# Layer norm, ReLU-feature linear attention and top-1 mixture of experts

A Trainium2 kernel in Tile, and a series of changes to it. Each change is traced through the code, then its result is given.

The kernel keeps `x` in four SBUF chunks, normalises each chunk, stores the normalised rows in the DRAM tile `xd`, and transposes them to feed the router and the value, key and query projections. `routing` gives every token a slot in 39 expert tiles of 128 rows by one-hot matmuls, and empty slots get index 4096 for the read of `xd` and rows from 4096 up for the write of `yd`. A loop of 19 steps pipelines the attention of the 16 batches, and the expert units (indirect gather, two matmul layers, indirect scatter) are interleaved with it. `fetch_y` waits on all 39 scatters, and `combine` adds the gated expert output to the attention residual and stores it. Semaphores and slot waits are generated from the tracked accesses of each tile, except for the scatters, which group "rows" leaves unordered among themselves.

## The reference

~~~python
import numpy as np
import jax
import jax.numpy as jnp
def _softmax(x, axis=-1):
    return jax.nn.softmax(x, axis=axis)
def _gelu(x):
    return jax.nn.gelu(x, approximate=True)
def _silu(x):
    return jax.nn.silu(x)
def _sigmoid(x):
    return jax.nn.sigmoid(x)
def _layernorm(x, axis=-1, eps=1e-05):
    m = jnp.mean(x, axis=axis, keepdims=True)
    v = jnp.var(x, axis=axis, keepdims=True)
    return (x - m) / jnp.sqrt(v + eps)
def _scatter_add(tgt, idx, src, axis=0):
    return tgt.at[idx].add(src)
def _segment_sum(src, seg, n):
    return jax.ops.segment_sum(src, seg, n)
kernel_name = 'mk_prb_d1_jaxref_r8_2b400a'
def setup_inputs(seed: int=0):
    np.random.seed(seed)
    _w = jnp.asarray
    def _L0_attn_setup():
        import jax, jax.numpy as jnp
        import numpy as np
        B, S, D, H, F = (4, 1024, 128, 16, 64)
        DK = D // H
        EPS = 1e-06
        def _heads(x, W, b):
            y = jnp.einsum('bsd,de->bse', x, W) + b
            return y.reshape(x.shape[0], x.shape[1], H, DK).transpose(0, 2, 1, 3)
        key = jax.random.key(seed)
        ks = jax.random.split(key, 6)
        scale = 1.0 / np.sqrt(D)
        x = jax.random.normal(ks[0], (B, S, D), dtype=jnp.float32)
        Wq = jax.random.normal(ks[1], (D, D), dtype=jnp.float32) * scale
        Wk = jax.random.normal(ks[2], (D, D), dtype=jnp.float32) * scale
        Wv = jax.random.normal(ks[3], (D, D), dtype=jnp.float32) * scale
        Wo = jax.random.normal(ks[4], (D, D), dtype=jnp.float32) * scale
        rw = jax.random.normal(ks[5], (H, DK, F), dtype=jnp.float32) / np.sqrt(DK)
        zb = jnp.zeros((D,), dtype=jnp.float32)
        return {'x': x, 'Wq': Wq, 'bq': zb, 'Wk': Wk, 'bk': zb, 'Wv': Wv, 'bv': zb, 'Wo': Wo, 'bo': zb, 'rw': rw}
    _L0_attn_in = _L0_attn_setup()
    def _L0_ffn_setup():
        import jax, jax.numpy as jnp
        import numpy as np
        E, H, I = (8, 128, 512)
        B, S = (4, 256)
        key = jax.random.key(seed)
        k0, k1, k2, k3 = jax.random.split(key, 4)
        s = 0.02
        return {'hidden_states': jax.random.normal(k0, (B, S, H), dtype=jnp.float32), 'w1': jax.random.normal(k1, (E, H, I), dtype=jnp.float32) * s, 'b1': jnp.zeros((E, I), dtype=jnp.float32), 'w2': jax.random.normal(k2, (E, I, H), dtype=jnp.float32) * s, 'b2': jnp.zeros((E, H), dtype=jnp.float32), 'wr': jax.random.normal(k3, (H, E), dtype=jnp.float32) * s, 'br': jnp.zeros((E,), dtype=jnp.float32)}
    _L0_ffn_in = _L0_ffn_setup()
    _d = {'L0_attn_x': _L0_attn_in['x'], 'L0_attn_Wq': _L0_attn_in['Wq'], 'L0_attn_bq': _L0_attn_in['bq'], 'L0_attn_Wk': _L0_attn_in['Wk'], 'L0_attn_bk': _L0_attn_in['bk'], 'L0_attn_Wv': _L0_attn_in['Wv'], 'L0_attn_bv': _L0_attn_in['bv'], 'L0_attn_Wo': _L0_attn_in['Wo'], 'L0_attn_bo': _L0_attn_in['bo'], 'L0_attn_rw': _L0_attn_in['rw'], 'L0_ffn_w1': _L0_ffn_in['w1'], 'L0_ffn_b1': _L0_ffn_in['b1'], 'L0_ffn_w2': _L0_ffn_in['w2'], 'L0_ffn_b2': _L0_ffn_in['b2'], 'L0_ffn_wr': _L0_ffn_in['wr'], 'L0_ffn_br': _L0_ffn_in['br']}
    _x0 = _d['L0_attn_x']
    _d['L0_attn_x'] = jax.random.normal(jax.random.fold_in(jax.random.key(seed), 1), (16, 256, 128), dtype=_x0.dtype)
    del _x0
    return _d
def reference(L0_attn_x, L0_attn_Wq, L0_attn_bq, L0_attn_Wk, L0_attn_bk, L0_attn_Wv, L0_attn_bv, L0_attn_Wo, L0_attn_bo, L0_attn_rw, L0_ffn_w1, L0_ffn_b1, L0_ffn_w2, L0_ffn_b2, L0_ffn_wr, L0_ffn_br):
    def _L0_attn_ref(x, Wq, bq, Wk, bk, Wv, bv, Wo, bo, rw):
        import jax, jax.numpy as jnp
        import numpy as np
        B, S, D, H, F = (4, 1024, 128, 16, 64)
        DK = D // H
        EPS = 1e-06
        def _heads(x, W, b):
            y = jnp.einsum('bsd,de->bse', x, W) + b
            return y.reshape(x.shape[0], x.shape[1], H, DK).transpose(0, 2, 1, 3)
        q = _heads(x, Wq, bq)
        k = _heads(x, Wk, bk)
        v = _heads(x, Wv, bv)
        qp = jax.nn.relu(jnp.einsum('bhsd,hdf->bhsf', q, rw)) + EPS
        kp = jax.nn.relu(jnp.einsum('bhsd,hdf->bhsf', k, rw)) + EPS
        kv = jnp.einsum('bhsf,bhsd->bhfd', kp, v)
        qkv = jnp.einsum('bhsf,bhfd->bhsd', qp, kv)
        norm = jnp.einsum('bhsf,bhf->bhs', qp, kp.sum(axis=2))
        out = qkv / (norm[..., None] + EPS)
        out = out.transpose(0, 2, 1, 3).reshape(x.shape[0], x.shape[1], D)
        return jnp.einsum('bsd,de->bse', out, Wo) + bo
    def _L0_ffn_ref(hidden_states, w1, b1, w2, b2, wr, br):
        import jax, jax.numpy as jnp
        import numpy as np
        E, H, I = (8, 128, 512)
        B, S = (4, 256)
        b, s, h = hidden_states.shape
        x = hidden_states.reshape(-1, h)
        logits = x @ wr + br
        probs = jax.nn.softmax(logits, axis=-1)
        top_p, top_i = jax.lax.top_k(probs, 2)
        gate = top_p[:, 0] / (top_p[:, 0] + top_p[:, 1])
        top1 = top_i[:, 0]
        out = jnp.zeros_like(x)
        n_experts = w1.shape[0]
        for e in range(n_experts):
            hmid = jax.nn.gelu(x @ w1[e] + b1[e], approximate=False)
            hout = hmid @ w2[e] + b2[e]
            mask = top1 == e
            out = out + jnp.where(mask[:, None], hout * gate[:, None], 0.0)
        return out.reshape(b, s, h)
    x = L0_attn_x
    xn = _layernorm(x, axis=-1)
    x = x + _L0_attn_ref(xn, L0_attn_Wq, L0_attn_bq, L0_attn_Wk, L0_attn_bk, L0_attn_Wv, L0_attn_bv, L0_attn_Wo, L0_attn_bo, L0_attn_rw) + _L0_ffn_ref(xn, L0_ffn_w1, L0_ffn_b1, L0_ffn_w2, L0_ffn_b2, L0_ffn_wr, L0_ffn_br)
    return x
_drawn_inputs = setup_inputs
def setup_inputs(seed=0):
    import zlib
    import numpy as np
    out = dict(_drawn_inputs(seed))
    spreads = {'L0_attn_bq': (0.0, 0.8),
     'L0_attn_bk': (0.0, 0.8),
     'L0_attn_bv': (0.0, 0.1),
     'L0_attn_bo': (0.0, 0.1),
     'L0_ffn_b1': (0.0, 0.636),
     'L0_ffn_b2': (0.0, 0.1),
     'L0_ffn_br': (0.0, 0.1)}
    factors = {}
    for name, (base, spread) in spreads.items():
        noise = np.random.default_rng([zlib.crc32(name.encode()), seed]).standard_normal(out[name].shape)
        drawn = base * np.exp(spread * noise) if base else spread * noise
        out[name] = jnp.asarray(drawn.astype(out[name].dtype))
    for name, factor in factors.items():
        out[name] = (out[name] * factor).astype(out[name].dtype)
    return out
~~~

## The kernel

This version passes the check below.

~~~python
from contextlib import ExitStack
import concourse.bass as bass
import concourse.tile as tile
from concourse import mybir
from concourse._compat import with_exitstack
from concourse.masks import make_identity, make_upper_triangular
F32 = mybir.dt.float32
I32 = mybir.dt.int32
AF = mybir.ActivationFunctionType
ALU = mybir.AluOpType
AX = mybir.AxisListType
PSUM = bass.MemoryType.PSUM
DRAM = bass.MemoryType.DRAM
P = 128
B, S, D = 16, 256, 128
NTOK = B * S
NT = NTOK // P
H, DK, F = 16, 8, 64
HF = H * F
NPAIR = H // 2
Q = 32
KW = P + 1
E, I = 8, 512
NC = I // P
NSLOT = NT + E - 1
W1O, W2O, B1O, B2O = 0, I, 2 * I, 2 * I + NC
WROW = B2O + D
EPS = 1e-6
LN_EPS = 1e-5
CHUNK_B = 4
NCHUNK = B // CHUNK_B
CT = 2 * CHUNK_B
NONE = NTOK
AHEAD = 3
FFN_FROM, FFN_TO = 4, 15
_COLS = {}
_n = 0
for _k, _w in [
    ("wv", D), ("wr", E), ("bv", D), ("br", E), ("bo", D),
    ("wq", D), ("wk", D), ("bq", 1), ("bk", 1), ("rwf", 2 * P), ("wo", D),
]:
    _COLS[_k] = (_n, _n + _w)
    _n += _w
CW = _n
CW0 = _COLS["bo"][1]
@with_exitstack
def attn_plus_top1_moe(ctx: ExitStack, tc: tile.TileContext, x, cpack, wpack, out):
    nc = tc.nc
    const = ctx.enter_context(tc.tile_pool(name="const", bufs=1))
    route = ctx.enter_context(tc.tile_pool(name="route", bufs=1))
    wpool = ctx.enter_context(tc.tile_pool(name="wpool", bufs=AHEAD + 2))
    xpool = ctx.enter_context(tc.tile_pool(name="xpool", bufs=AHEAD + 2))
    norm = ctx.enter_context(tc.tile_pool(name="norm", bufs=4))
    xnp = ctx.enter_context(tc.tile_pool(name="xnp", bufs=2))
    work = ctx.enter_context(tc.tile_pool(name="work", bufs=2))
    work3 = ctx.enter_context(tc.tile_pool(name="work3", bufs=3))
    dram = ctx.enter_context(tc.tile_pool(name="dram", bufs=1, space=DRAM))
    ps_f = ctx.enter_context(tc.tile_pool(name="ps_f", bufs=4, space=PSUM))
    ps_sm = ctx.enter_context(tc.tile_pool(name="ps_sm", bufs=3, space=PSUM))
    ps_h = ctx.enter_context(tc.tile_pool(name="ps_h", bufs=1, space=PSUM))
    x_v = x.rearrange("b (p j) d -> p b j d", j=2)
    out_v = out.rearrange("b (p j) d -> p b j d", j=2)
    xc = []
    for c in range(NCHUNK):
        t = const.tile([P, CHUNK_B, 2, D], F32, name=f"x_{c}")
        step = 2 if c == 0 else CHUNK_B
        for i in range(0, CHUNK_B, step):
            b0 = c * CHUNK_B + i
            nc.sync.dma_start(out=t[:, i : i + step], in_=x_v[:, b0 : b0 + step])
        xc.append(t)
    cw0 = const.tile([P, CW0], F32, name="cw0")
    nc.scalar.dma_start(out=cw0, in_=cpack[:, :CW0])
    cw1 = const.tile([P, CW - CW0], F32, name="cw1")
    nc.scalar.dma_start(out=cw1, in_=cpack[:, CW0:])
    def cst(k):
        a, z = _COLS[k]
        return cw0[:, a:z] if z <= CW0 else cw1[:, a - CW0 : z - CW0]
    wvr = cw0[:, : D + E]
    bv_bc, br_bc, bo_bc = cst("bv"), cst("br"), cst("bo")
    ident = const.tile([P, P], F32, name="ident")
    make_identity(nc, ident)
    tri = const.tile([P, P], F32, name="tri")
    make_upper_triangular(nc, tri, val=1.0, diag=True)
    ones = const.tile([P, P], F32, name="ones")
    nc.gpsimd.memset(ones, 1.0)
    zeros = const.tile([1, P], F32, name="zeros")
    nc.vector.memset(zeros, 0.0)
    iota_i = const.tile([P, P], I32, name="iota_i")
    nc.gpsimd.iota(iota_i, pattern=[[1, P]], base=0, channel_multiplier=0)
    iota_f = const.tile([P, P], F32, name="iota_f")
    nc.vector.tensor_copy(iota_f, iota_i)
    pid_i = const.tile([P, 1], I32, name="pid_i")
    nc.gpsimd.iota(pid_i, pattern=[[1, 1]], base=0, channel_multiplier=1)
    pid_f = const.tile([P, 1], F32, name="pid_f")
    nc.vector.tensor_copy(pid_f, pid_i)
    tok_i = const.tile([P, NT], I32, name="tok_i")
    nc.gpsimd.iota(tok_i, pattern=[[S, B], [1, 2]], base=-NONE, channel_multiplier=2)
    tok_f = const.tile([P, NT], F32, name="tok_f")
    nc.vector.tensor_copy(tok_f, tok_i)
    slot_i = const.tile([P, NSLOT], I32, name="slot_i")
    nc.gpsimd.iota(slot_i, pattern=[[P, NSLOT]], base=0, channel_multiplier=1)
    slot_f = const.tile([P, NSLOT], F32, name="slot_f")
    nc.vector.tensor_copy(slot_f, slot_i)
    hid_i = const.tile([P, 1], I32, name="hid_i")
    nc.vector.tensor_scalar(hid_i, pid_i, 3, 1, ALU.logical_shift_right, ALU.bitwise_and)
    hid_f = const.tile([P, 1], F32, name="hid_f")
    nc.vector.tensor_copy(hid_f, hid_i)
    hmask = const.tile([P, P], F32, name="hmask")
    nc.vector.tensor_scalar(hmask[:, :F], hid_f.to_broadcast([P, F]), 0.0, None, ALU.is_equal)
    nc.vector.tensor_scalar(hmask[:, F:], hid_f.to_broadcast([P, F]), 1.0, None, ALU.is_equal)
    xd = dram.tile([NTOK + 1, D], F32, name="xd")
    yd = dram.tile([NTOK + NSLOT * P, D], F32, name="yd")
    xd_v = xd[:NTOK].rearrange("(b p j) d -> p b j d", p=P, j=2)
    yd_v = yd[:NTOK].rearrange("(b p j) d -> p b j d", p=P, j=2)
    kps = []
    for i in range(2):
        t = const.tile([P, 2, NPAIR, KW], F32, name=f"kp_{i}")
        nc.gpsimd.memset(t[:, :, :, P:], EPS)
        kps.append(t)
    xnT, vaug = [], []
    lg = route.tile([P, NT, E], F32, name="lg")
    nc.sync.dma_start(out=xd[NTOK:], in_=zeros)
    def layernorm(c):
        xf = xc[c].rearrange("p b j d -> p (b j) d")
        st = norm.tile([P, CHUNK_B, 6], F32, name="st")
        for i in range(CHUNK_B):
            nc.vector.bn_stats(st[:, i, :], xc[c][:, i].rearrange("p j d -> p d j"))
        st3 = st.rearrange("p b (j s) -> p (b j) s", s=3)
        var = norm.tile([P, CT], F32, name="var")
        nc.vector.tensor_scalar(var, st3[:, :, 2], 1.0 / D, LN_EPS, ALU.mult, ALU.add)
        sd = norm.tile([P, CT], F32, name="sd")
        nc.scalar.activation(sd, var, AF.Sqrt)
        rs = norm.tile([P, CT], F32, name="rs")
        nc.vector.reciprocal(rs, sd)
        nc.vector.tensor_mul(rs, rs, var)
        nc.vector.tensor_add(sd, sd, rs)
        nc.vector.tensor_scalar_mul(sd, sd, 0.5)
        rstd = norm.tile([P, CT], F32, name="rstd")
        nc.vector.reciprocal(rstd, sd)
        nmr = norm.tile([P, CT], F32, name="nmr")
        nc.vector.scalar_tensor_tensor(nmr, st3[:, :, 1], -1.0, rstd, ALU.mult, ALU.mult)
        xn_c = xnp.tile([P, CT, D], F32, tag="xn", name="xn")
        xnT_c = xnp.tile([P, CT, P], F32, tag="xnT", name="xnT", bufs=3)
        va_c = const.tile([P, CT, NPAIR, Q], F32, name=f"va_{c}")
        nc.gpsimd.memset(va_c[:, :, :, Q // 2 :], 1.0)
        for i in range(CT):
            nc.scalar.activation(
                xn_c[:, i, :], xf[:, i, :], AF.Identity, bias=nmr[:, i : i + 1], scale=rstd[:, i : i + 1]
            )
        nc.sync.dma_start(
            out=xd_v[:, c * CHUNK_B : (c + 1) * CHUNK_B], in_=xn_c.rearrange("p (b j) d -> p b j d", j=2)
        )
        for g in range(CT // 4):
            pt = ps_sm.tile([P, 4, P], F32, tag="sm", name="pt")
            for i in range(4):
                nc.tensor.transpose(pt[:, i, :], xn_c[:, 4 * g + i, :], ident)
            nc.scalar.copy(xnT_c[:, 4 * g : 4 * g + 4, :], pt)
        for g in range(CT // 2):
            pv = ps_f.tile([P, 2, D + E], F32, tag="f", name="pv")
            for i in range(2):
                nc.tensor.matmul(pv[:, i, :], xnT_c[:, 2 * g + i, :], wvr, start=True, stop=True)
            i0 = c * CT + 2 * g
            nc.vector.tensor_add(
                lg[:, i0 : i0 + 2, :], pv[:, :, D:], br_bc.unsqueeze(1).to_broadcast([P, 2, E])
            )
            nc.vector.tensor_add(
                va_c[:, 2 * g : 2 * g + 2, :, : Q // 2],
                pv[:, :, :D].rearrange("p t (h d) -> p t h d", d=Q // 2),
                bv_bc.rearrange("p (h d) -> p h d", d=Q // 2).unsqueeze(1).to_broadcast([P, 2, NPAIR, Q // 2]),
            )
        xnT.append(xnT_c)
        vaug.append(va_c)
    rt = {}
    def routing():
        def bc_e(a):
            return a.unsqueeze(2).to_broadcast([P, NT, E])
        m1 = route.tile([P, NT], F32, name="m1")
        nc.vector.tensor_reduce(m1, lg, AX.X, ALU.max)
        oh = route.tile([P, NT, E], F32, name="oh")
        nc.vector.tensor_tensor(oh, lg, bc_e(m1), ALU.is_equal)
        rank = route.tile([P, E], F32, name="rank")
        nc.vector.tensor_scalar(rank, iota_f[:, :E], -1.0, float(E), ALU.mult, ALU.add)
        nc.vector.tensor_mul(oh, oh, rank.unsqueeze(1).to_broadcast([P, NT, E]))
        first = route.tile([P, NT], F32, name="first")
        nc.vector.tensor_reduce(first, oh, AX.X, ALU.max)
        nc.vector.tensor_tensor(oh, oh, bc_e(first), ALU.is_equal)
        ohf = oh.rearrange("p t e -> p (t e)")
        pref_ps = ps_sm.tile([P, NT, E], F32, tag="sm", name="pref_ps")
        nc.tensor.matmul(pref_ps.rearrange("p t e -> p (t e)"), tri, ohf, start=True, stop=True)
        tot_ps = ps_sm.tile([P, NT, E], F32, tag="sm", name="tot_ps")
        nc.tensor.matmul(tot_ps.rearrange("p t e -> p (t e)"), ones, ohf, start=True, stop=True)
        tot = route.tile([P, E, NT], F32, name="tot")
        nc.vector.tensor_copy(tot, tot_ps.rearrange("p t e -> p e t"))
        one_et = route.tile([P, E * NT], F32, name="one_et")
        nc.vector.memset(one_et, 1.0)
        run = route.tile([P, E, NT], F32, name="run")
        nc.vector.tensor_tensor_scan(
            run.rearrange("p e t -> p (e t)"), one_et, tot.rearrange("p e t -> p (e t)"), 0.0, ALU.mult, ALU.add
        )
        cnt = route.tile([P, E], F32, name="cnt")
        nc.vector.tensor_reduce(cnt, tot, AX.X, ALU.add)
        gt = route.tile([P, E, NT], F32, name="gt")
        edge = route.tile([P, NT], F32, name="edge")
        nc.vector.tensor_scalar_mul(edge, iota_f[:, :NT], float(P))
        nc.vector.tensor_tensor(
            gt,
            cnt.unsqueeze(2).to_broadcast([P, E, NT]),
            edge.unsqueeze(1).to_broadcast([P, E, NT]),
            ALU.is_gt,
        )
        ntile = route.tile([P, E], F32, name="ntile")
        nc.vector.tensor_reduce(ntile, gt, AX.X, ALU.add)
        cum = route.tile([P, E], F32, name="cum")
        nc.vector.tensor_tensor_scan(cum, one_et[:, :E], ntile, 0.0, ALU.mult, ALU.add)
        off = route.tile([P, E], F32, name="off")
        nc.vector.tensor_sub(off, cum, ntile)
        nc.vector.tensor_scalar(off, off, float(P), -1.0, ALU.mult, ALU.add)
        nc.vector.tensor_sub(off, off, run[:, :, NT - 1])
        nc.vector.tensor_add(off, off, cnt)
        nc.vector.tensor_sub(run, run, tot)
        nc.vector.tensor_add(run, run, off.unsqueeze(2).to_broadcast([P, E, NT]))
        slot = route.tile([P, NT, E], F32, name="slot")
        nc.vector.tensor_add(slot, pref_ps, run.rearrange("p e t -> p t e"))
        nc.vector.tensor_mul(slot, slot, oh)
        dest_f = route.tile([P, NT], F32, name="dest_f")
        nc.vector.tensor_reduce(dest_f, slot, AX.X, ALU.add)
        dest = route.tile([P, NT], I32, name="dest")
        nc.vector.tensor_copy(dest, dest_f)
        lo_i = route.tile([P, NT], I32, name="lo_i")
        nc.vector.tensor_scalar(lo_i, dest, P - 1, None, ALU.bitwise_and)
        hi_i = route.tile([P, NT], I32, name="hi_i")
        nc.vector.tensor_scalar(hi_i, dest, 7, None, ALU.logical_shift_right)
        lo_f = route.tile([P, NT], F32, name="lo_f")
        nc.vector.tensor_copy(lo_f, lo_i)
        hi_f = route.tile([P, NT], F32, name="hi_f")
        nc.vector.tensor_copy(hi_f, hi_i)
        high = route.tile([P, NT, NSLOT], F32, name="high")
        nc.vector.tensor_tensor(
            high,
            iota_f[:, :NSLOT].unsqueeze(1).to_broadcast([P, NT, NSLOT]),
            hi_f.unsqueeze(2).to_broadcast([P, NT, NSLOT]),
            ALU.is_equal,
        )
        nc.vector.tensor_mul(high, high, tok_f.unsqueeze(2).to_broadcast([P, NT, NSLOT]))
        ps_tok = ps_sm.tile([P, NSLOT], F32, tag="sm", name="ps_tok")
        for g in range(NT // CT):
            tiles = slice(g * CT, (g + 1) * CT)
            low = xnp.tile([P, CT, P], F32, tag="xn", name="low")
            nc.vector.tensor_tensor(
                low,
                iota_f.unsqueeze(1).to_broadcast([P, CT, P]),
                lo_f[:, tiles].unsqueeze(2).to_broadcast([P, CT, P]),
                ALU.is_equal,
            )
            for i in range(g * CT, (g + 1) * CT):
                nc.tensor.matmul(ps_tok, low[:, i % CT, :], high[:, i, :], start=(i == 0), stop=(i == NT - 1))
        token = route.tile([P, NSLOT], I32, name="token")
        routed = nc.vector.tensor_scalar_add(token, ps_tok, float(NONE))
        spare = route.tile([P, NSLOT], F32, name="spare")
        nc.vector.scalar_tensor_tensor(spare, ps_tok, 0.0, slot_f, ALU.is_equal, ALU.mult)
        row = route.tile([P, NSLOT], I32, name="row")
        nc.vector.scalar_tensor_tensor(row, spare, float(NONE), ps_tok, ALU.add, ALU.add)
        le = route.tile([1, NSLOT, E], F32, name="le")
        nc.vector.tensor_tensor(
            le,
            cum[:1].unsqueeze(1).to_broadcast([1, NSLOT, E]),
            iota_f[:1, :NSLOT].unsqueeze(2).to_broadcast([1, NSLOT, E]),
            ALU.is_le,
        )
        exp_f = route.tile([1, NSLOT], F32, name="exp_f")
        nc.vector.tensor_reduce(exp_f, le, AX.X, ALU.add)
        expert = route.tile([1, NSLOT], I32, name="expert")
        nc.vector.tensor_scalar_min(expert, exp_f, float(E - 1))
        lg2 = route.tile([P, NT, E], F32, name="lg2")
        nc.vector.scalar_tensor_tensor(lg2, oh, -3.0e38, lg, ALU.mult, ALU.add)
        gate = route.tile([P, NT], F32, name="gate")
        nc.vector.tensor_reduce(gate, lg2, AX.X, ALU.max)
        nc.vector.tensor_sub(gate, gate, m1)
        nc.scalar.activation(gate, gate, AF.Exp)
        nc.vector.tensor_scalar_add(gate, gate, 1.0)
        nc.vector.reciprocal(gate, gate)
        rt.update(token=token, row=row, expert=expert, gate=gate, routed=routed)
    def after(ins, earlier, why, kind=mybir.DependencyClass.Sync):
        tc.add_manual_dep(
            ins.ins,
            earlier.ins.name,
            mybir.DependencyInfo(kind, mybir.DependencyReason.DATA),
            reason=why,
        )
    proj, feats = {}, {}
    def project(k):
        c, i0 = 4 * k // CT, 4 * k % CT
        rhs = xnT[c][:, i0 : i0 + 4, :].rearrange("p t k -> p (t k)")
        res = []
        for w, bias, name in (("wk", "bk", "kT"), ("wq", "bq", "qT")):
            pp = ps_sm.tile([P, 512], F32, tag="sm", name="pp")
            nc.tensor.matmul(pp, cst(w), rhs, start=True, stop=True)
            t = work.tile([P, 4, P], F32, name=name)
            nc.scalar.activation(t.rearrange("p t k -> p (t k)"), pp, AF.Identity, bias=cst(bias))
            res.append(t)
        proj[k] = res
    def key_features(b):
        kT = proj[b // 2][0]
        kp = kps[b % 2]
        pk = [ps_f.tile([P, 2, 2 * P], F32, tag="f", name="pk") for _ in range(4)]
        for t in range(2):
            for g in range(4):
                rows = slice(Q * g, Q * g + Q)
                nc.tensor.matmul(
                    pk[g][:, t, :], kT[rows, 2 * (b % 2) + t, :], cst("rwf")[rows], start=True, stop=True
                )
        for g in range(4):
            nc.scalar.activation(
                kp[:, :, 2 * g : 2 * g + 2, :P], pk[g].rearrange("p t (j f) -> p t j f", f=P), AF.Relu
            )
    def query_features(k, i):
        qT = proj[k][1].rearrange("p t k -> p (t k)")
        if i == 0:
            feats[k] = work.tile([P, NPAIR, 4 * P], F32, name="qpT")
        pq = [ps_f.tile([P, 512], F32, tag="f", name="pq") for _ in range(4)]
        for u in range(2):
            cols = slice(u * S, (u + 1) * S)
            for g in range(4):
                rows = slice(Q * g, Q * g + Q)
                nc.tensor.matmul(
                    pq[g][:, cols],
                    cst("rwf")[rows, i * P : (i + 1) * P],
                    qT[rows, cols],
                    start=True,
                    stop=True,
                )
        for g in range(4):
            nc.vector.tensor_scalar(feats[k][:, 2 * g + i, :], pq[g], 0.0, EPS, ALU.max, ALU.add)
    state = {}
    def keys_values(b):
        c, bl = b // CHUNK_B, b % CHUNK_B
        kp = kps[b % 2]
        pkv = ps_sm.tile([P, 2, KW], F32, tag="sm", name="pkv")
        for r in range(2):
            for t in range(2):
                for q in range(4):
                    j = 4 * r + q
                    nc.tensor.matmul(
                        pkv[Q * q : Q * q + Q, r, :],
                        vaug[c][:, 2 * bl + t, j, :],
                        kp[:, t, j, :],
                        start=(t == 0),
                        stop=(t == 1),
                    )
        kvm = work.tile([P, 2, P], F32, name="kvm")
        for r in range(2):
            nc.vector.scalar_tensor_tensor(
                kvm[:, r, :], pkv[:, r, :P], pkv[:, r, P:], hmask, ALU.add, ALU.mult
            )
        state[b] = kvm
    def transpose_kv(b):
        kvm = state[b]
        pt = ps_sm.tile([P, 2, P], F32, tag="sm", name="pt_kv")
        for r in range(2):
            nc.tensor.transpose(pt[:, r, :], kvm[:, r, :], ident)
        nd = work.tile([P, 2, 4, Q], F32, name="nd")
        nc.scalar.copy(nd.rearrange("p r q c -> p r (q c)"), pt)
        state[b] = nd
    def attend(b):
        nd = state[b]
        qpT = feats[b // 2]
        cols = slice((b % 2) * S, (b % 2 + 1) * S)
        pa = ps_sm.tile([P, 2, S], F32, tag="sm", name="pa")
        for r in range(2):
            for q in range(4):
                nc.tensor.matmul(
                    pa[Q * q : Q * q + Q, r, :], nd[:, r, q, :], qpT[:, 4 * r + q, cols], start=True, stop=True
                )
        at = work.tile([P, 2, S // Q, 2, 2, DK], F32, name="at")
        nc.vector.transpose(at.rearrange("p r b a h d -> p (r b a h d)"), pa.rearrange("p r s -> p (r s)"))
        den = work.tile([P, 2, S // Q, 2], F32, name="den")
        nc.vector.tensor_scalar_add(den, at[:, :, :, 1, :, 0], EPS)
        nc.vector.reciprocal(den, den)
        att = work.tile([P, S // Q, 2, 2, DK], F32, name="att")
        for r in range(2):
            nc.vector.tensor_mul(
                att[:, :, r], at[:, r, :, 0], den[:, r].unsqueeze(3).to_broadcast([P, S // Q, 2, DK])
            )
        attT = work.tile([P, 2, P], F32, name="attT")
        nc.vector.transpose(attT.rearrange("p t k -> p (t k)"), att.rearrange("p b r h d -> p (b r h d)"))
        state[b] = attT
    def output(b):
        c, bl = b // CHUNK_B, b % CHUNK_B
        attT = state.pop(b)
        pw = ps_sm.tile([P, 2, D], F32, tag="sm", name="pw")
        for t in range(2):
            nc.tensor.matmul(pw[:, t, :], attT[:, t, :], cst("wo"), start=True, stop=True)
        nc.vector.tensor_add(xc[c][:, bl], pw, xc[c][:, bl])
    def add_bias(c):
        xf = xc[c].rearrange("p b j d -> p (b j) d")
        ins = nc.vector.tensor_add(xf, xf, bo_bc.unsqueeze(1).to_broadcast([P, CT, D]))
        after(ins, rt["routed"], "behind the routing", mybir.DependencyClass.NoSync)
    def fetch_y(b0, n):
        yg = work3.tile([P, n, 2, D], F32, name="yg")
        ins = nc.sync.dma_start(out=yg, in_=yd_v[:, b0 : b0 + n])
        for sc in scattered:
            after(ins, sc, "the rows of all tokens are in place")
        for b in range(b0, b0 + n):
            ygs[b] = yg[:, b - b0]
    def combine(b):
        c, bl = b // CHUNK_B, b % CHUNK_B
        res = work3.tile([P, 2, D], F32, name="res")
        for t in range(2):
            i = 2 * b + t
            nc.vector.scalar_tensor_tensor(
                res[:, t, :], ygs[b][:, t, :], rt["gate"][:, i : i + 1], xc[c][:, bl, t, :], ALU.mult, ALU.add
            )
        nc.sync.dma_start(out=out_v[:, b], in_=res)
    fs, ygs, scattered = {}, {}, []
    def ffn_fetch(s):
        xg = xpool.tile([P, D], F32, name="xg")
        nc.gpsimd.indirect_dma_start(
            out=xg,
            out_offset=None,
            in_=xd[:, :],
            in_offset=bass.IndirectOffsetOnAxis(ap=rt["token"][:, s : s + 1], axis=0),
        )
        w = wpool.tile([P, WROW], F32, name="w")
        e = nc.sync.value_load(rt["expert"][:1, s : s + 1], min_val=0, max_val=E - 1)
        nc.sync.dma_start(out=w, in_=wpack[bass.ds(e, 1)].rearrange("e p w -> (e p) w"))
        fs[s] = (w, xg)
    def ffn_in(s):
        w, xg = fs[s]
        pt = ps_sm.tile([P, P], F32, tag="sm", name="pt_x")
        nc.tensor.transpose(pt, xg, ident)
        xT = work3.tile([P, P], F32, name="xT")
        nc.vector.tensor_copy(xT, pt)
        fs[s] = (w, xT)
    def ffn_up(s):
        w, xT = fs[s]
        ph = ps_h.tile([P, NC, P], F32, tag="h", name="ph")
        hT = work3.tile([P, NC, P], F32, name="hT")
        for i in range(NC):
            nc.tensor.matmul(ph[:, i, :], w[:, W1O + i * P : W1O + (i + 1) * P], xT, start=True, stop=True)
        for i in range(NC):
            nc.scalar.activation(hT[:, i, :], ph[:, i, :], AF.Gelu, bias=w[:, B1O + i : B1O + i + 1])
        fs[s] = (w, hT)
    def ffn_down(s):
        w, hT = fs.pop(s)
        py = ps_sm.tile([P, D], F32, tag="sm", name="py")
        for i in range(NC):
            nc.tensor.matmul(
                py, hT[:, i, :], w[:, W2O + i * P : W2O + (i + 1) * P], start=(i == 0), stop=(i == NC - 1)
            )
        y = work3.tile([P, D], F32, name="y")
        nc.vector.tensor_add(y, py, w[:, B2O:])
        ins = nc.gpsimd.indirect_dma_start(
            out=yd[:, :],
            out_offset=bass.IndirectOffsetOnAxis(ap=rt["row"][:, s : s + 1], axis=0),
            in_=y,
            in_offset=None,
        )
        tc.declare_no_dep(ins.ins, group="rows", reason="the rows of other tokens")
        tc.add_to_no_dep_group("rows", ins.ins)
        scattered.append(ins)
    def ffn_step(s):
        if s == 0:
            for i in range(AHEAD):
                yield lambda i=i: ffn_fetch(i)
        if s + AHEAD < NSLOT:
            yield lambda: ffn_fetch(s + AHEAD)
        if s < NSLOT:
            yield lambda: ffn_in(s)
        if 0 <= s - 1 < NSLOT:
            yield lambda: ffn_up(s - 1)
        if 0 <= s - 2 < NSLOT:
            yield lambda: ffn_down(s - 2)
    def attn_step(b):
        k = b // 2
        if b < B:
            yield lambda: key_features(b)
        if 0 <= b - 1 < B:
            yield lambda: keys_values(b - 1)
        if b < B:
            yield lambda: query_features(k, b % 2)
        if 0 <= b - 2 < B:
            yield lambda: attend(b - 2)
        if 0 <= b - 1 < B:
            yield lambda: transpose_kv(b - 1)
        if b in (2, 3, 4, 5):
            yield lambda: add_bias(b - 2)
        if b % 2 == 1 and k + 1 < B // 2:
            yield lambda: project(k + 1)
        if 0 <= b - 3 < B:
            yield lambda: output(b - 3)
    layernorm(0)
    layernorm(1)
    project(0)
    ffn_units = [u for s in range(NSLOT + 2) for u in ffn_step(s)]
    n_ffn = 0
    combined = 0
    for b in range(B + 3):
        if b == 1:
            layernorm(2)
        if b == 2:
            layernorm(3)
            routing()
        units = list(attn_step(b))
        share = 0.0
        if b >= FFN_FROM:
            left = max(1, FFN_TO - b)
            share = (len(ffn_units) - n_ffn) / left / len(units)
        due = 0.0
        for u in units:
            u()
            due += share
            while due >= 1.0 and n_ffn < len(ffn_units):
                ffn_units[n_ffn]()
                n_ffn += 1
                due -= 1.0
        if b >= FFN_TO:
            while n_ffn < len(ffn_units):
                ffn_units[n_ffn]()
                n_ffn += 1
            while combined <= b - 4 and combined < 8 * (b - FFN_TO + 1):
                if combined % 2 == 0:
                    fetch_y(combined, 2)
                combine(combined)
                combined += 1
    while combined < B:
        if combined % 2 == 0:
            fetch_y(combined, 2)
        combine(combined)
        combined += 1
def kernel(**inputs):
    import numpy as np
    import concourse.bacc as bacc
    from concourse.bass_utils import run_bass_kernel_spmd
    def a(n):
        return np.asarray(inputs[n])
    rw = a("L0_attn_rw")
    cpack = np.zeros((P, CW), dtype=np.float32)
    def put(k, v):
        cpack[:, _COLS[k][0] : _COLS[k][1]] = v
    for k, n in (("wv", "attn_Wv"), ("wq", "attn_Wq"), ("wk", "attn_Wk"), ("wr", "ffn_wr")):
        put(k, a(f"L0_{n}"))
    put("wo", a("L0_attn_Wo").reshape(2, 4, 2 * DK, D).transpose(1, 0, 2, 3).reshape(D, D))
    for k, n in (("bv", "attn_bv"), ("bo", "attn_bo"), ("br", "ffn_br")):
        put(k, a(f"L0_{n}")[None, :])
    for k, n in (("bq", "attn_bq"), ("bk", "attn_bk")):
        put(k, a(f"L0_{n}")[:, None])
    for h in range(H):
        rows = slice(h * DK, (h + 1) * DK)
        cf = _COLS["rwf"][0] + (h % 4) * F
        cpack[rows, cf : cf + F] = rw[h]
    arrays = {"x": np.ascontiguousarray(a("L0_attn_x")), "cpack": cpack}
    w1 = np.asarray(inputs["L0_ffn_w1"])
    w2 = np.asarray(inputs["L0_ffn_w2"]).reshape(E, NC, P, D).transpose(0, 2, 1, 3).reshape(E, P, NC * D)
    b1 = np.asarray(inputs["L0_ffn_b1"]).reshape(E, NC, P).transpose(0, 2, 1)
    b2 = np.broadcast_to(np.asarray(inputs["L0_ffn_b2"])[:, None, :], (E, P, D))
    arrays["wpack"] = np.ascontiguousarray(np.concatenate([w1, w2, b1, b2], axis=2))
    nc = bacc.Bacc("TRN2", target_bir_lowering=False, num_devices=1)
    fed, args = {}, []
    for n, v in arrays.items():
        fed[f"in_{n}_dram"] = v
        args.append(nc.dram_tensor(f"in_{n}_dram", v.shape, mybir.dt.from_np(v.dtype), kind="ExternalInput").ap())
    out = nc.dram_tensor("out_dram", (B, S, D), F32, kind="ExternalOutput").ap()
    with tile.TileContext(nc) as tc:
        attn_plus_top1_moe(tc, *args, out)
    r = run_bass_kernel_spmd(nc, [fed], core_ids=[0])
    return r.results[0]["out_dram"]
~~~

## The check

Each version is built for the chip and then run in the instruction-level simulator with its race detector on. The run must end, and the outputs must be finite and agree with the reference within bounds. A version can fail by a data race (a PSUM bank conflict among them), a semaphore race, a deadlock, NaN or inf, wrong values, a read of memory that it has not written, or a refusal by the build. The simulator fills memory that was never written with NaN and refuses most reads of bytes that still belong to an earlier tile. Tile gives a tile its slot at its first write; tiles of one tag take their slots in the order in which the code first writes them, while other ready work may be reordered; a deadlock over slots is found when the kernel is built.

## Change 1, to the kernel above

~~~diff
--- before.py
+++ after.py
@@ -396,7 +396,7 @@
         ins = nc.vector.tensor_add(xf, xf, bo_bc.unsqueeze(1).to_broadcast([P, CT, D]))
         after(ins, rt["routed"], "behind the routing", mybir.DependencyClass.NoSync)
     def fetch_y(b0, n):
-        yg = work3.tile([P, n, 2, D], F32, name="yg")
+        yg = work.tile([P, n, 2, D], F32, name="yg")
         ins = nc.sync.dma_start(out=yg, in_=yd_v[:, b0 : b0 + n])
         for sc in scattered:
             after(ins, sc, "the rows of all tokens are in place")
@@ -404,7 +404,7 @@
             ygs[b] = yg[:, b - b0]
     def combine(b):
         c, bl = b // CHUNK_B, b % CHUNK_B
-        res = work3.tile([P, 2, D], F32, name="res")
+        res = work.tile([P, 2, D], F32, name="res")
         for t in range(2):
             i = 2 * b + t
             nc.vector.scalar_tensor_tensor(
~~~

The change moves the `yg` tile of `fetch_y` and the `res` tile of `combine` from `work3`, with three buffers per tag, to `work`, with two. Two things are to be checked: whether every `combine` that reads a `yg` tile can finish before a later `fetch_y` needs that slot, and whether each `res` tile is stored to `out_v` before its slot is written again.

`fetch_y` runs only when `combined % 2 == 0`, with `n` equal to 2, so eight `yg` tiles serve sixteen batches. The code order is `fetch_y(0, 2)`, `combine(0)`, `combine(1)`, `fetch_y(2, 2)` and so on. The third tile reuses the first slot, whose only readers, `combine(0)` and `combine(1)`, stand earlier in the code. They need `rt["gate"]`, `xc` and a `res` slot, and none of these comes from a later fetch. Where a pair is split over steps the order is the same: `fetch_y(12, 2)` is at step 16, `combine(13)` at step 17, and `fetch_y(14, 2)` at step 18. Each reload therefore waits on finished reads, without a circle.

Each `combine` writes both halves of one `res` tile and then issues `nc.sync.dma_start(out=out_v[:, b], in_=res)`. The store is an accessor, so the slot is released only after it completes, and `combine(b + 2)` waits for that. The store needs nothing but `res`. No other tile of `work` is named `yg` or `res`, and the SBUF use of these two tags falls from 9 KiB to 6 KiB per partition.

Verdict: it passes the check.

Result: the version passed the check.

## Change 2, on top of change 1

~~~diff
--- before.py
+++ after.py
@@ -32,7 +32,7 @@
 CT = 2 * CHUNK_B
 NONE = NTOK
 AHEAD = 3
-FFN_FROM, FFN_TO = 4, 15
+FFN_FROM, FFN_TO = 3, 14
 _COLS = {}
 _n = 0
 for _k, _w in [
@@ -120,7 +120,8 @@
     xnT, vaug = [], []
     lg = route.tile([P, NT, E], F32, name="lg")
     nc.sync.dma_start(out=xd[NTOK:], in_=zeros)
-    def layernorm(c):
+    stats = {}
+    def statistics(c):
         xf = xc[c].rearrange("p b j d -> p (b j) d")
         st = norm.tile([P, CHUNK_B, 6], F32, name="st")
         for i in range(CHUNK_B):
@@ -139,6 +140,9 @@
         nc.vector.reciprocal(rstd, sd)
         nmr = norm.tile([P, CT], F32, name="nmr")
         nc.vector.scalar_tensor_tensor(nmr, st3[:, :, 1], -1.0, rstd, ALU.mult, ALU.mult)
+        stats[c] = (xf, rstd, nmr)
+    def layernorm(c):
+        xf, rstd, nmr = stats[c]
         xn_c = xnp.tile([P, CT, D], F32, tag="xn", name="xn")
         xnT_c = xnp.tile([P, CT, P], F32, tag="xnT", name="xnT", bufs=3)
         va_c = const.tile([P, CT, NPAIR, Q], F32, name=f"va_{c}")
@@ -190,7 +194,9 @@
         tot_ps = ps_sm.tile([P, NT, E], F32, tag="sm", name="tot_ps")
         nc.tensor.matmul(tot_ps.rearrange("p t e -> p (t e)"), ones, ohf, start=True, stop=True)
         tot = route.tile([P, E, NT], F32, name="tot")
-        nc.vector.tensor_copy(tot, tot_ps.rearrange("p t e -> p e t"))
+        nc.scalar.copy(tot, tot_ps.rearrange("p t e -> p e t"))
+        pref = route.tile([P, NT, E], F32, name="pref")
+        nc.scalar.copy(pref, pref_ps)
         one_et = route.tile([P, E * NT], F32, name="one_et")
         nc.vector.memset(one_et, 1.0)
         run = route.tile([P, E, NT], F32, name="run")
@@ -220,7 +226,7 @@
         nc.vector.tensor_sub(run, run, tot)
         nc.vector.tensor_add(run, run, off.unsqueeze(2).to_broadcast([P, E, NT]))
         slot = route.tile([P, NT, E], F32, name="slot")
-        nc.vector.tensor_add(slot, pref_ps, run.rearrange("p e t -> p t e"))
+        nc.vector.tensor_add(slot, pref, run.rearrange("p e t -> p t e"))
         nc.vector.tensor_mul(slot, slot, oh)
         dest_f = route.tile([P, NT], F32, name="dest_f")
         nc.vector.tensor_reduce(dest_f, slot, AX.X, ALU.add)
@@ -242,18 +248,22 @@
             ALU.is_equal,
         )
         nc.vector.tensor_mul(high, high, tok_f.unsqueeze(2).to_broadcast([P, NT, NSLOT]))
-        ps_tok = ps_sm.tile([P, NSLOT], F32, tag="sm", name="ps_tok")
-        for g in range(NT // CT):
-            tiles = slice(g * CT, (g + 1) * CT)
-            low = xnp.tile([P, CT, P], F32, tag="xn", name="low")
-            nc.vector.tensor_tensor(
-                low,
-                iota_f.unsqueeze(1).to_broadcast([P, CT, P]),
-                lo_f[:, tiles].unsqueeze(2).to_broadcast([P, CT, P]),
-                ALU.is_equal,
-            )
-            for i in range(g * CT, (g + 1) * CT):
-                nc.tensor.matmul(ps_tok, low[:, i % CT, :], high[:, i, :], start=(i == 0), stop=(i == NT - 1))
+        rt.update(lo_f=lo_f, high=high, oh=oh, m1=m1, cum=cum)
+        rt["ps_tok"] = ps_h.tile([P, NSLOT], F32, tag="h", name="ps_tok")
+    def invert(g):
+        ps_tok, lo_f, high = rt["ps_tok"], rt["lo_f"], rt["high"]
+        tiles = slice(g * CT, (g + 1) * CT)
+        low = xnp.tile([P, CT, P], F32, tag="xn", name="low")
+        nc.vector.tensor_tensor(
+            low,
+            iota_f.unsqueeze(1).to_broadcast([P, CT, P]),
+            lo_f[:, tiles].unsqueeze(2).to_broadcast([P, CT, P]),
+            ALU.is_equal,
+        )
+        for i in range(g * CT, (g + 1) * CT):
+            nc.tensor.matmul(ps_tok, low[:, i % CT, :], high[:, i, :], start=(i == 0), stop=(i == NT - 1))
+    def slots():
+        ps_tok, cum = rt["ps_tok"], rt["cum"]
         token = route.tile([P, NSLOT], I32, name="token")
         routed = nc.vector.tensor_scalar_add(token, ps_tok, float(NONE))
         spare = route.tile([P, NSLOT], F32, name="spare")
@@ -271,6 +281,9 @@
         nc.vector.tensor_reduce(exp_f, le, AX.X, ALU.add)
         expert = route.tile([1, NSLOT], I32, name="expert")
         nc.vector.tensor_scalar_min(expert, exp_f, float(E - 1))
+        rt.update(token=token, row=row, expert=expert, routed=routed)
+    def gates():
+        oh, m1 = rt["oh"], rt["m1"]
         lg2 = route.tile([P, NT, E], F32, name="lg2")
         nc.vector.scalar_tensor_tensor(lg2, oh, -3.0e38, lg, ALU.mult, ALU.add)
         gate = route.tile([P, NT], F32, name="gate")
@@ -279,7 +292,7 @@
         nc.scalar.activation(gate, gate, AF.Exp)
         nc.vector.tensor_scalar_add(gate, gate, 1.0)
         nc.vector.reciprocal(gate, gate)
-        rt.update(token=token, row=row, expert=expert, gate=gate, routed=routed)
+        rt["gate"] = gate
     def after(ins, earlier, why, kind=mybir.DependencyClass.Sync):
         tc.add_manual_dep(
             ins.ins,
@@ -404,7 +417,7 @@
             ygs[b] = yg[:, b - b0]
     def combine(b):
         c, bl = b // CHUNK_B, b % CHUNK_B
-        res = work.tile([P, 2, D], F32, name="res")
+        res = work3.tile([P, 2, D], F32, name="res")
         for t in range(2):
             i = 2 * b + t
             nc.vector.scalar_tensor_tensor(
@@ -476,10 +489,10 @@
             yield lambda: key_features(b)
         if 0 <= b - 1 < B:
             yield lambda: keys_values(b - 1)
+        if 0 <= b - 2 < B:
+            yield lambda: attend(b - 2)
         if b < B:
             yield lambda: query_features(k, b % 2)
-        if 0 <= b - 2 < B:
-            yield lambda: attend(b - 2)
         if 0 <= b - 1 < B:
             yield lambda: transpose_kv(b - 1)
         if b in (2, 3, 4, 5):
@@ -488,19 +501,20 @@
             yield lambda: project(k + 1)
         if 0 <= b - 3 < B:
             yield lambda: output(b - 3)
-    layernorm(0)
-    layernorm(1)
+    for c in range(NCHUNK):
+        statistics(c)
+    for c in range(NCHUNK):
+        layernorm(c)
     project(0)
+    routing()
     ffn_units = [u for s in range(NSLOT + 2) for u in ffn_step(s)]
     n_ffn = 0
     combined = 0
     for b in range(B + 3):
+        units = list(attn_step(b))
         if b == 1:
-            layernorm(2)
-        if b == 2:
-            layernorm(3)
-            routing()
-        units = list(attn_step(b))
+            units[1:1] = [lambda: invert(0), lambda: invert(1)]
+            units[4:4] = [lambda: invert(2), lambda: invert(3), slots, gates]
         share = 0.0
         if b >= FFN_FROM:
             left = max(1, FFN_TO - b)
~~~

The change runs all `statistics` and `layernorm` calls before `project(0)`, splits off the later parts of `routing` and spreads them over step 1, starts the FFN a step earlier and moves `ps_tok` to `ps_h`. Two things are to be checked: whether the fourth `xnT` tile can get one of three slots without waiting on work that depends on it, and whether `ps_tok` keeps its bank from `invert(0)` until `slots` has read it.

`layernorm` now runs for all four chunks before `project(0)`, and each call makes one `xnT` tile under `bufs=3`. `project(k)` reads `xnT[4 * k // CT]`, so `xnT[0]` is held until `project(1)`, a unit of step 1. `xnT[1]` and `xnT[2]` are held until `project(3)` and `project(5)`. The first `nc.scalar.copy(xnT_c[:, 4 * g : 4 * g + 4, :], pt)` of `layernorm(3)` thus waits for `project(1)`.

`project(1)` must first write `pp`, of tag "sm". `routing()` stands before step 1 and writes `pref_ps` under that tag, so `pp` comes after it. The matmul into `pref_ps` reads `ohf`, which derives from `lg` over all 32 tiles. Tiles 24 to 31 of `lg` come from `pv` matmuls that read the fourth `xnT`. The circle closes: fourth `xnT`, `project(1)`, `pref_ps`, `lg`, fourth `xnT`.

`ps_tok` is the first tile of tag "h". `ph` follows it in that tag, so the single bank stays with `ps_tok` until `slots` has read it. That place holds, but the schedule cannot get so far.

Verdict: it deadlocks.

Result: the version deadlocked.

~~~text
DeadlockException: Deadlock detected!
Tile xnT_356 (needed by I-373, InstTensorCopy from kernel.py::161) is waiting for a slot of tag 'xnT' (without tag= or offset=, a tile's tag is its name) of pool 'xnp' (bufs=3); all of that tag's slots are held by xnT_221, xnT_266, xnT_311.
If the tiles on a line above must be live at the same time, raise bufs= for their tag or give some of them another tag.
  line 577, in kernel: with tile.TileContext(nc) as tc:
~~~

## Change 3, to the kernel above

~~~diff
--- before.py
+++ after.py
@@ -32,7 +32,7 @@
 CT = 2 * CHUNK_B
 NONE = NTOK
 AHEAD = 3
-FFN_FROM, FFN_TO = 4, 15
+FFN_FROM, FFN_TO = 3, 14
 _COLS = {}
 _n = 0
 for _k, _w in [
~~~

The change sets `FFN_FROM, FFN_TO` to `3, 14`, so that the expert units are spread over steps one earlier and combining starts one step earlier. Two things are to be checked: whether `routing` has set `rt["token"]` and `rt["expert"]` before the first `ffn_fetch` is traced, and whether each `combine` follows the `output` of its batch and a `fetch_y` that waits on all scatters.

`routing()` is called at `b == 2`, before that step's units, and ends with `rt.update(token=token, row=row, expert=expert, ...)`. The list `ffn_units` holds lambdas, 4 × 39 = 156 of them, so building it reads nothing from `rt`. At step 3 `left` is 11 and `units` has 8 entries, so `share` is about 1.77, and `ffn_fetch(0)` is traced right after `key_features(3)`. Both entries exist by then. `layernorm(3)`, the last writer of `xd`, is also in step 2, so the gather has a tracked dependency on every row.

At step 14 the `while n_ffn < len(ffn_units)` loop empties the list before any `fetch_y`, so `scattered` holds all 39 scatters and each fetch gets 39 Sync dependencies. `combine` is bounded by `combined <= b - 4`, while `output(b - 3)` runs in step b. Step 14 combines 0 to 7, with outputs up to 11 traced. Step 15 takes 8 to 11, steps 16 to 18 take 12 to 14, and batch 15 follows the loop, after `output(15)` at step 18. `add_bias` ended at step 5.

Verdict: it passes the check.

Result: the version passed the check.

## Change 4, to the kernel above

~~~diff
--- before.py
+++ after.py
@@ -190,7 +190,9 @@
         tot_ps = ps_sm.tile([P, NT, E], F32, tag="sm", name="tot_ps")
         nc.tensor.matmul(tot_ps.rearrange("p t e -> p (t e)"), ones, ohf, start=True, stop=True)
         tot = route.tile([P, E, NT], F32, name="tot")
-        nc.vector.tensor_copy(tot, tot_ps.rearrange("p t e -> p e t"))
+        nc.scalar.copy(tot, tot_ps.rearrange("p t e -> p e t"))
+        pref = route.tile([P, NT, E], F32, name="pref")
+        nc.scalar.copy(pref, pref_ps)
         one_et = route.tile([P, E * NT], F32, name="one_et")
         nc.vector.memset(one_et, 1.0)
         run = route.tile([P, E, NT], F32, name="run")
~~~

The change copies `tot_ps` into `tot` on the scalar engine instead of the vector engine, and adds a scalar copy of `pref_ps` into a new tile `pref`. Two things are to be checked: whether `pref_ps` holds its slot until both the copy into `pref` and the add into `slot` have read it, and whether `tot` is complete in expert-major order before the scan reads it.

`pref_ps` has two readers after this edit: `nc.scalar.copy(pref, pref_ps)` and the unchanged `nc.vector.tensor_add(slot, pref_ps, run.rearrange("p e t -> p t e"))`. A slot is released after every accessor, so both hold it. The scalar copy needs only the matmul. The add needs `run`, which no later tile of tag "sm" feeds, and `ps_tok` has the third of three slots, so nothing closes a circle. The two reads share a bank, and generated waits serialise same-bank accesses by two engines.

`tot` is written by one instruction whose source is `tot_ps.rearrange("p t e -> p e t")`, the pattern the vector copy had. The output is contiguous with 32 tiles per expert, and its counts of at most 128 are exact in fp32. `tensor_tensor_scan` reads `tot`, so the vector engine waits for the scalar copy to complete.

`pref` is never read, which costs 1 KiB per partition in `route`. The printed pools come to about 206 KiB, and the Trainium skill's page "SBUF — State Buffer" gives ≈208 KiB usable.

Verdict: it passes the check.

Result: the version passed the check.

## Change 5, to the kernel above

~~~diff
--- before.py
+++ after.py
@@ -97,10 +97,6 @@
     nc.gpsimd.iota(tok_i, pattern=[[S, B], [1, 2]], base=-NONE, channel_multiplier=2)
     tok_f = const.tile([P, NT], F32, name="tok_f")
     nc.vector.tensor_copy(tok_f, tok_i)
-    slot_i = const.tile([P, NSLOT], I32, name="slot_i")
-    nc.gpsimd.iota(slot_i, pattern=[[P, NSLOT]], base=0, channel_multiplier=1)
-    slot_f = const.tile([P, NSLOT], F32, name="slot_f")
-    nc.vector.tensor_copy(slot_f, slot_i)
     hid_i = const.tile([P, 1], I32, name="hid_i")
     nc.vector.tensor_scalar(hid_i, pid_i, 3, 1, ALU.logical_shift_right, ALU.bitwise_and)
     hid_f = const.tile([P, 1], F32, name="hid_f")
@@ -109,7 +105,7 @@
     nc.vector.tensor_scalar(hmask[:, :F], hid_f.to_broadcast([P, F]), 0.0, None, ALU.is_equal)
     nc.vector.tensor_scalar(hmask[:, F:], hid_f.to_broadcast([P, F]), 1.0, None, ALU.is_equal)
     xd = dram.tile([NTOK + 1, D], F32, name="xd")
-    yd = dram.tile([NTOK + NSLOT * P, D], F32, name="yd")
+    yd = dram.tile([NTOK + 1, D], F32, name="yd")
     xd_v = xd[:NTOK].rearrange("(b p j) d -> p b j d", p=P, j=2)
     yd_v = yd[:NTOK].rearrange("(b p j) d -> p b j d", p=P, j=2)
     kps = []
@@ -256,10 +252,6 @@
                 nc.tensor.matmul(ps_tok, low[:, i % CT, :], high[:, i, :], start=(i == 0), stop=(i == NT - 1))
         token = route.tile([P, NSLOT], I32, name="token")
         routed = nc.vector.tensor_scalar_add(token, ps_tok, float(NONE))
-        spare = route.tile([P, NSLOT], F32, name="spare")
-        nc.vector.scalar_tensor_tensor(spare, ps_tok, 0.0, slot_f, ALU.is_equal, ALU.mult)
-        row = route.tile([P, NSLOT], I32, name="row")
-        nc.vector.scalar_tensor_tensor(row, spare, float(NONE), ps_tok, ALU.add, ALU.add)
         le = route.tile([1, NSLOT, E], F32, name="le")
         nc.vector.tensor_tensor(
             le,
@@ -279,7 +271,7 @@
         nc.scalar.activation(gate, gate, AF.Exp)
         nc.vector.tensor_scalar_add(gate, gate, 1.0)
         nc.vector.reciprocal(gate, gate)
-        rt.update(token=token, row=row, expert=expert, gate=gate, routed=routed)
+        rt.update(token=token, expert=expert, gate=gate, routed=routed)
     def after(ins, earlier, why, kind=mybir.DependencyClass.Sync):
         tc.add_manual_dep(
             ins.ins,
@@ -451,7 +443,7 @@
         nc.vector.tensor_add(y, py, w[:, B2O:])
         ins = nc.gpsimd.indirect_dma_start(
             out=yd[:, :],
-            out_offset=bass.IndirectOffsetOnAxis(ap=rt["row"][:, s : s + 1], axis=0),
+            out_offset=bass.IndirectOffsetOnAxis(ap=rt["token"][:, s : s + 1], axis=0),
             in_=y,
             in_offset=None,
         )
~~~

The change drops `slot_i`, `slot_f`, `spare` and `row`, shrinks `yd` to `NTOK + 1` rows and scatters the expert outputs by `rt["token"]`. Two things are to be checked: whether the `ffn_down` scatters, left unordered by group `"rows"`, write disjoint rows of `yd`, and whether every index in `token`, those of empty slots included, lies within `yd` and leaves real tokens' rows intact.

`token` is `ps_tok` plus 4096, and `ps_tok` is 0 wherever no token lands, so every empty slot carries index 4096. There are 39 × 128 = 4992 slots for 4096 tokens. The 896 empty ones span at least seven of the 39 tiles, as the tails of experts' last tiles or as unused tiles at the end. Each such tile's scatter writes row 4096 of `yd`.

Group "rows" removes the dependencies between scatters. `y` has three buffers, so scatter s + 3 follows scatter s through the reuse of its slot, but nothing orders s, s + 1 and s + 2. An expert with one or two tiles puts its padding within two tiles of its predecessor's, and unused tiles are neighbours. Two writes of row 4096 can then be in flight together, and the Trainium skill's page "DMA: Bandwidth & Descriptors" says nothing orders DMAs across the 16 engines.

Index 4096 lies inside the 4097 rows, and tokens own rows 0 to 4095. `yd_v` stops at `NTOK`, so a chip's output would be unharmed. The race detector still rejects the unordered writes to `yd`.

Verdict: it fails with a data race.

Result: the version failed with a data race.

~~~text
RaceCondition: Single-core race (core 0)
WRITE(yd_137) without proper synchronization with prior op WRITE(yd_137) that updates DMASW6_49 to 32, but this WRITE only waited on DMASW6_49 >= 16. Both are SDMA packets (numbered per (queue, engine) ring, over the whole run, in the order their producers registered them): prior is packets on SWDGE queue 0 (qPoolDynamic) engines 12,13,14,15 (#14 on engine 0); current is packets on SWDGE queue 0 (qPoolDynamic) engines 0,1,2,3,4,5,6,7,8,9,10,11,12,13,14,15 (#18 on engine 0): the two DMAs spray these bytes over their engines differently (or the simulator does not know which engine moves which by [cut]
[cut]
~~~
